# A change to a kernel

A Trainium2 kernel in raw Bass. Each change is traced through the code before it is run; then its result is given, and at the end why.

## The inputs

From the reference program:

~~~python
kernel_name = 'mk_conv_attn_hybrid_d2_conv_nhwc256_8cb289'
~~~

The reference program's inputs, by name, type and shape:

~~~text
x: float32 [8, 32, 32, 256]
L0_conv_conv_w: float32 [3, 3, 256, 192]
L0_conv_conv_b: float32 [192]
L0_conv_qkv_w: float32 [256, 192]
L0_conv_qkv_b: float32 [192]
L0_conv_attn_w: float32 [64, 64]
L0_conv_attn_b: float32 [64]
L0_conv_key_rel_w: float32 [63, 8]
L0_conv_key_rel_h: float32 [63, 8]
L1_attn_W_q: float32 [256, 128]
L1_attn_W_k: float32 [256, 128]
L1_attn_W_v: float32 [256, 128]
L1_attn_W_o: float32 [128, 256]
L1_attn_b_o: float32 [256]
L1_ffn_Wr: float32 [256, 8]
L1_ffn_br: float32 [8]
L1_ffn_W1: float32 [8, 256, 512]
L1_ffn_b1: float32 [8, 512]
L1_ffn_W2: float32 [8, 512, 256]
L1_ffn_b2: float32 [8, 256]
L1_ffn_gamma: float32 [256]
L1_ffn_beta: float32 [256]
~~~

## The kernel

This version passes the check below. Parts that the changes do not touch are left out, as marked.

~~~python
import concourse.bass as bass
from concourse import mybir
from contextlib import ExitStack
f32 = mybir.dt.float32
f32r = mybir.dt.float32r
ALU = mybir.AluOpType
ACT = mybir.ActivationFunctionType
AX = mybir.AxisListType
P = 128
B, H, W, C = 8, 32, 32, 256
TOK = H * W
TT = TOK // P
KC = C // P
# ... lines 14 to 18 left out
HALF = TOK // 2
# ... lines 20 to 24 left out
E, F, TOPK = 8, 512, 2
FC = F // P
FIRST = B // 2
def bits(ap):
    return ap.bitcast(f32)
# ... lines 30 to 43 left out
def convolutions(nc, x, conv_w, conv_b, qkv_w, qkv_b, rel_w, rel_h, q_all, bd_hi, bd_lo, hl, rel_stored, mixT_d, kq_d, rel_d, va_d):
    with ExitStack() as ctx:
        sb = lambda name, shape, dt=f32: ctx.enter_context(nc.sbuf_tensor(name, shape, dt))
        sem = lambda name: ctx.enter_context(nc.semaphore(name))
        ident = sb("c_ident", [P, P])
# ... lines 49 to 64 left out
        own = sb("c_own", [P, 2, GROUPS, HG])
# ... lines 66 to 84 left out
        vT = sb("c_vT", [P, TOK])
# ... lines 86 to 88 left out
        w_loaded, w_split, consts = sem("c_w_loaded"), sem("c_w_split"), sem("c_consts")
# ... lines 90 to 108 left out
        before = lambda b: FIRST * len(UNITS) + (b - FIRST) * len(UNITS_REL) if later(b) else b * len(UNITS)
# ... lines 110 to 118 left out
        def rel_bank(u):
            return acc[u][:].rearrange("p (i b n) -> p i b n", i=4, b=FIRST)
# ... lines 121 to 130 stand in the diff
            def _(sp):
                def load(p):
# ... lines 133 to 152 left out
                def image(b, ahead):
# ... lines 154 to 163 left out
                    sp.dma_start(mixT_d[b, 1, 0:CONV_OUT - P], cst[0:CONV_OUT - P, 1, :]).then_inc(cst_stored, 16)
# ... lines 165 to 168 left out
                    if later(b):
                        sp.wait_ge(unit_read[bank(b, "rel", RU - 1)], read(b, "rel", RU - 1))
# ... lines 171 to 179 stand in the diff
                sp.wait_ge(va_stored, 16 * GROUPS * (B + 1))
            @block.gpsimd
            def _(pool):
# ... lines 183 to 462 left out
def attention(nc, q_all, bd_hi, bd_lo, shared, first_stored, kq_d, rel_d, va_d, att_d, w1, w2, w_d):
# ... lines 464 to 468 left out
    with ExitStack() as ctx:
        sb = lambda name, shape, dt=f32: ctx.enter_context(nc.sbuf_tensor(name, shape, dt))
        sem = lambda name: ctx.enter_context(nc.semaphore(name))
        ident = sb("a_ident", [P, P])
# ... lines 473 to 476 left out
        nmax = sb("a_nmax", [P, HG, TT])
        mrow = sb("a_mrow", [2 * TT, HG // 2, P], f32r)
        sm = [ctx.enter_context(nc.psum_tensor(f"a_sm{i}", [P, TOK], f32)) for i in range(2)]
        made = sem("a_made")
        built = [sem(f"a_built{i}") for i in range(BUFS)]
        loaded = [sem(f"a_loaded{i}") for i in range(BUFS)]
# ... lines 483 to 597 left out
            def _(sp):
                load_queries(sp, 0, 0)
                sp.wait_ge(built[0], 1)
                load_keys(sp, 0, 0)
                sp.wait_ge(first_stored, 32 * len(RELS))
                load_queries(sp, 1, 1)
                sp.wait_ge(built[1], 1)
                load_keys(sp, 1, 1)
                for r, (wh, g) in enumerate(RELS):
                    sp.wait_ge(rel_lo, RU * (r + 1))
                    for part in range(2):
                        sp.dma_start(rel_d[FIRST:B, g, wh, part].rearrange("b p n -> p b n"), bits(hl[r % 2][:, part])).then_inc(rel_stored[r], 16)
                maxima(sp, 0, 0, True)
                for stored in rel_stored:
                    sp.wait_ge(stored, 32)
            @block.gpsimd
            def _(pool):
                nc.gpsimd.memset(ones_hot[:], 0.0)
                pool.drain()
                xs, ys = [[0, H // 2], [-1, W]], [[-1, H // 2], [0, W]]
                for base, pattern in ((ROW_W[0], xs), (ROW_W[1], xs), (ROW_H[0], ys), (ROW_H[1], ys), (ROW_M, [[0, HALF]])):
                    nc.gpsimd.affine_select(out=ones_hot[:], in_=ones_hot[:], compare_op=ALU.not_equal, fill=1.0, base=-base,
                                            pattern=pattern, channel_multiplier=1)
                    pool.drain()
                nc.gpsimd.sem_inc(made, 1)
                make_identity(nc, pool, ident[:], made)
                for n in range(2):
                    double_queries(pool, n, n)
            @block.scalar
            def _(act):
                for r, (wh, g) in enumerate(RELS):
                    if r == 1:
                        act.wait_ge(made, 1)
                        for h in range(HG):
                            last = nc.scalar.activation(kf[1][:, h].rearrange("p (a n) -> p a n", a=2), both_halves, ACT.Copy)
                        last.then_inc(built[1], 1)
                        act.wait_ge(first_stored, 32 * len(RELS))
                    elif r:
                        act.wait_ge(rel_stored[r - 2], 32)
                    for n in range(RU):
                        act.wait_ge(rel_done, r * RU + n + 1)
                        nc.scalar.activation(rel_target(hl[r % 2][:, 0], wh, n), rel_ps[n % BANKS][:], ACT.Copy).then_inc(rel_hi, 1)
            @block.vector
            def _(dve):
                dve.wait_ge(made, 1)
                for h in range(HG):
                    last = nc.vector.tensor_copy(kf[0][:, h].rearrange("p (a n) -> p a n", a=2), both_halves)
                last.then_inc(built[0], 1)
                for what, i, n in order:
                    if what == "rel":
                        dve.wait_ge(rel_hi, i * RU + n + 1)
                        wh = RELS[i][0]
                        nc.vector.tensor_tensor(rel_target(hl[i % 2][:, 1], wh, n), rel_ps[n % BANKS][:],
                                                rel_target(bits(hl[i % 2][:, 0]), wh, n), ALU.subtract).then_inc(rel_lo, 1)
                    elif what == "logits":
                        logits_max(dve, 0, n, 0, n)
                    else:
                        first_pass_maxima(dve, 0, True, i)
# ... lines 656 to 684 left out
        probs = bits(shared[:])
# ... lines 686 to 688 left out
        with nc.Block() as block:
# ... lines 690 to 705 left out
                def period(n, j, more, ahead):
                    if ahead:
                        load(n + 2, (j + 2) % BUFS)
                    if not (isinstance(n, int) and n == 0):
                        store(n - 1)
                    if more:
                        maxima(sp, n + 1, (j + 1) % BUFS, ahead)
# ... lines 713 to 762 left out
                def period(n, j, more, ahead):
                    for u in range(NS):
                        t, h, half = u // (2 * HG), u // 2 % HG, u % 2
                        act.wait_ge(st_done, n * NS + u + 1)
                        if h == half == 0:
                            act.wait_ge(pv_done, n * 2 * TT + 2 * t + 2)
                        nc.scalar.activation(probs[:, t % 2, h, half * HALF:(half + 1) * HALF], st[half][:], ACT.Exp
                                             ).then_inc(exp_done, 1)
                        if u in (3, 7) and not (isinstance(n, int) and n == 0):
                            copy_out(n - 1, u // 4)
# ... lines 773 to 776 left out
            def _(dve):
                def period(n, j, more, ahead):
                    if more:
                        first_pass_maxima(dve, n + 1, ahead)
                all_groups(dve, period)
            @block.tensor
            def _(pe):
# ... lines 784 to 818 left out
                pe.sem_inc(exp_done, 2)
                pe.sem_inc(pv_done, 4)
                pe.sem_inc(out_ready, 2)
# ... lines 822 to 828 stand in the diff
        sem = lambda name: ctx.enter_context(nc.semaphore(name))
        QT = TT // 2
        ident = sb("b_ident", [P, P])
# ... lines 832 to 852 left out
        vT32 = sb("b_vT32", [P, HALF])
        v_sb = [sb(f"b_v{s}", [P, TT, U]) for s in range(2)]
        nmax, ssum, rsum = sb("b_nmax", [P, TT]), sb("b_ssum", [P, TT]), sb("b_rsum", [P, TT])
# ... lines 856 to 867 stand in the diff
        sums_loaded = [sem(f"b_sums_loaded{i}") for i in range(2)]
        sums_inv, sums_stored = sem("b_sums_inv"), sem("b_sums_stored")
# ... lines 870 to 877 left out
        s_done, max_ready, exp_done = sem("b_s_done"), sem("b_max_s"), sem("b_exp_done")
# ... lines 879 to 886 stand in the diff
        HI_STEPS = B_STEPS[2:]
# ... lines 888 to 909 left out
        def period(b, s, before, after):
            steps = []
            for i in range(TT):
                steps.append(("scores", i, b, s))
                steps += [(what, k, b + d, s if d == 0 else 1 - s) for what, k, d in BETWEEN[i]
                          if d == 0 or (d == 1 and after) or (d == -1 and before)]
            return steps
# ... lines 917 to 926 stand in the diff
        pair = lambda t: slice(2 * t, 2 * t + 2)
# ... lines 928 to 930 left out
        with nc.Block() as block:
            @block.sync
            def _(sp):
# ... lines 934 to 953 left out
                def load_x(n, s, j, wait=True):
# ... lines 955 to 957 left out
                    sp.dma_start(xb[s][:, j * QT:(j + 1) * QT, :], x_v[n, :, j * QT:(j + 1) * QT, :]).then_inc(x_loaded[j], 16)
                def store_t(n, j):
                    sp.wait_ge(c_read, n * NCS + c_at("out", 2 * j + 1) + 2)
                    sp.nop(nofuse=True)
                    sp.dma_start(t_v[n, :, j * QT:(j + 1) * QT, :], t_sb[j][:]).then_inc(t_stored[j], 16)
                def store_v(n, j):
# ... lines 964 to 971 stand in the diff
                        if after:
# ... lines 973 to 998 left out
                    load_sums(b)
# ... lines 1000 to 1006 stand in the diff
                    sp.wait_ge(x_loaded[j], 16)
                    load_x(1, 1, j, False)
                sp.wait_ge(sums_stored, 32)
                for j in range(2):
# ... lines 1011 to 1029 stand in the diff
                nc.gpsimd.memset(wp[:], 0.0).then_inc(consts, 1)
                make_identity(nc, pool, ident[:], consts)
                def run(steps):
                    for what, k, n, s in steps:
                        if what == "var":
                            pool.wait_ge(var_ready, n * 2 + k + 1)
                            nc.gpsimd.tensor_tensor(rstd[:, k], var[:, k], power[:], ALU.pow).then_inc(rstd_ready, 1)
                        if what == "vvar":
                            pool.wait_ge(vart_ready, n * 2 + k + 1)
                            nc.gpsimd.tensor_tensor(rstdt[:, k], vart[:, k], power[:], ALU.pow).then_inc(rstdt_ready, 1)
                all_images(pool, run)
            @block.scalar
            def _(act):
                def run(steps):
                    for what, k, n, s in steps:
# ... lines 1045 to 1067 left out
                        elif what == "grow":
                            j, i = k // QT, k % QT
                            nc.scalar.activation(xb[s][:, k, :], xb[s][:, k, :], ACT.Identity, bias=shift[s][:, j, i:i + 1],
                                                 scale=grow[s][:, j, i:i + 1]).then_inc(grown_ready, 1)
# ... lines 1072 to 1079 left out
                        elif what == "v":
                            act.wait_ge(a_done, n * NA + a_at("v", k) + 1)
                            nc.scalar.activation(vT32[:], a_ps[:], ACT.Copy).then_inc(a_read, 1)
                        elif what == "vt":
                            act.wait_ge(a_done, n * NA + a_at("vt", k) + 1)
                            nc.scalar.activation(v_sb[s][:, k * QT:(k + 1) * QT, :], a_ps[:].rearrange("p (t u) -> p t u", u=U),
                                                 ACT.Copy).then_inc(a_read, 1)
                        elif what == "turn":
# ... lines 1088 to 1098 stand in the diff
                    for h in range(HG):
                        act.dma_start(wp[32 * h:32 * h + DH, g], attn_w[(g * HG + h) * DH:(g * HG + h + 1) * DH]).then_inc(proj_loaded, 16)
                act.dma_start(pb[DK:P], attn_b.rearrange("(p a) -> p a", a=1)).then_inc(proj_loaded, 16)
                for i, w in enumerate((w_q, w_k, w_v)):
                    act.dma_start(w_st[:, :, i], w.rearrange("(k p) u -> p k u", p=P)).then_inc(w_loaded, 16)
                act.dma_start(wo[:], w_o).then_inc(w_loaded, 16)
                act.dma_start(bo[:], b_o.rearrange("(a c) -> a c", a=1).to_broadcast([P, C])).then_inc(w_loaded, 16)
# ... lines 1106 to 1109 left out
            def _(dve):
                def spread(buf, st, m, v, ready):
# ... lines 1112 to 1120 left out
                def run(steps):
                    for what, k, n, s in steps:
# ... lines 1123 to 1165 left out
                        elif what == "out":
# ... lines 1167 to 1170 left out
                            for t in range(2 * k, 2 * k + 2):
                                last = nc.vector.scalar_tensor_tensor(t_sb[k // 2][:, t % QT, :], by_tile(c_ps[:])[:, t % 2, :], rsum[:, t:t + 1],
# ... lines 1173 to 1182 left out
            def _(pe):
# ... lines 1184 to 1263 left out
                pe.sem_inc(exp_done, 1)
                pe.sem_inc(pT_ready, 1)
                pe.sem_inc(o_read, 1)
                pe.sem_inc(a_read, 1)
                pe.sem_inc(b_read, 1)
                pe.sem_inc(c_read, 1)
# ... lines 1270 to 1350 stand in the diff
        sem = lambda name: ctx.enter_context(nc.semaphore(name))
        HT = TT // 2
        UNITS = 2 * TOPK * FC
        LATE = 3
        HB = 4
        GB = 4
# ... lines 1357 to 1367 stand in the diff
        v_lo = [sb(f"x_v_lo{s}", [P, KC, TOK], f32r) for s in range(2)]
        t_sb = sb("x_t", [P, HT, C])
        hid = [sb(f"x_hid{i}", [P, HALF]) for i in range(GB)]
        h_hi = [sb(f"x_h_hi{i}", [P, HALF], f32r) for i in range(HB)]
        h_lo = [sb(f"x_h_lo{i}", [P, HALF], f32r) for i in range(HB)]
        z = sb("x_z", [P, KC, HALF])
        zt = sb("x_zt", [P, HT, C])
        st6, mv = sb("x_st6", [P, HT, 6]), sb("x_mv", [P, HT, 2])
        var, rstd, shift = sb("x_var", [P, HT]), sb("x_rstd", [P, HT]), sb("x_shift", [P, HT])
# ... lines 1377 to 1383 stand in the diff
        h_done, hid_ready, hhi_ready, h_split, y_done = (sem(f"x_{n}") for n in ("h_done", "hid_s", "hhi_s", "h_split", "y_done"))
        z_ready, turned, power_ready = sem("x_z_s"), sem("x_turned"), sem("x_power_s")
        var_ready, rstd_ready, shift_ready, normed_ready, out_ready, out_stored = (
            sem(f"x_{n}") for n in ("var_s", "rstd_s", "shift_s", "normed_s", "out_s", "out_stored"))
        def period(b, s, before, after):
# ... lines 1389 to 1402 left out
                    steps.append(("split", k - UNITS + 4, b + 1, 1 - s))
            return steps
# ... lines 1405 to 1421 stand in the diff
                out_v = out.rearrange("b h w c -> b (h w) c").rearrange("b (t p) c -> b p t c", p=P)
                t_v = t_d.rearrange("b (t p) c -> b p t c", p=P)
# ... lines 1424 to 1458 stand in the diff
                    sp.nop(nofuse=True)
                    sp.dma_start(out_v[n, :, j * HT:(j + 1) * HT, :], t_sb[:]).then_inc(out_stored, 16)
                def image(b, s, before, after):
                    if after:
                        load_experts(b + 1, 1 - s)
                    if before:
                        store(b - 1, 1)
# ... lines 1466 to 1481 stand in the diff
                def run(steps):
                    for what, k, n, s in steps:
                        if what == "shift":
                            pool.wait_ge(var_ready, n * 2 + k + 1)
                            nc.gpsimd.tensor_tensor(rstd[:], var[:], power[:], ALU.pow).then_inc(rstd_ready, 1)
                nc.gpsimd.memset(power[:], -0.5)
                make_identity(nc, pool, ident[:], consts)
                all_images(pool, run)
            @block.scalar
            def _(act):
# ... lines 1492 to 1498 stand in the diff
                        if what == "hidden":
                            j, e, f = unit(k)
# ... lines 1501 to 1518 stand in the diff
                row = lambda r: r[:].rearrange("p (a c) -> p a c", a=1).to_broadcast([P, HT, C])
                def run(steps):
                    for what, k, n, s in steps:
# ... lines 1522 to 1536 stand in the diff
                            dve.wait_ge(turned, n * 2 + k)
                            for c in range(KC):
                                last = nc.vector.scalar_tensor_tensor(z[:, c, :], y_ps[k][c][:], b2w[s][:, c:c + 1], vT[s][:, c, half(k)],
                                                                      ALU.add, ALU.add)
# ... lines 1541 to 1553 left out
                        if what == "norm":
                            dve.wait_ge(rows_loaded, 32)
                            dve.wait_ge(t_loaded, n * 32 + k * 16 + 16)
                            nc.vector.tensor_tensor(t_sb[:], t_sb[:], row(bet), ALU.add)
                        if what == "final":
                            dve.wait_ge(normed_ready, n * 2 + k + 1)
# ... lines 1560 to 1565 stand in the diff
                def run(steps):
                    for what, k, n, s in steps:
# ... lines 1568 to 1581 left out
                        if what == "expert":
# ... lines 1583 to 1588 left out
                            first, last = e + f == 0, e == TOPK - 1 and f == FC - 1
# ... lines 1590 to 1594 left out
                        if what == "turn":
                            pe.wait_ge(z_ready, n * 2 + k + 3)
                            pe.wait_ge(normed_ready, n * 2 + k)
                            for i in range(HT):
                                for c in range(KC):
                                    m = nc.tensor.transpose(by_tile(i)[:, tile(c)], z[:, c, tile(i)], ident[:])
                            m.then_inc(turned, 1)
                pe.sem_inc(hid_ready, 2)
                pe.sem_inc(h_split, GB)
# ... lines 1604 to 1610 stand in the diff
    _operands["conv"] = operands
def attention_phase(nc, *operands):
    _operands["attention"] = operands
def self_attention_phase(nc, *operands):
    _operands["self_attention"] = operands
def router_phase(nc, *operands):
    _operands["router"] = operands
def expert_phase(nc, w1, b1, w2, b2, gamma, beta, t_d, vT_d, wts_d, idx_d, out):
    x, conv_w, conv_b, qkv_w, qkv_b, rel_w, rel_h = _operands["conv"][:7]
# ... lines 1620 to 1625 stand in the diff
          nc.sbuf_tensor("p_bd_lo", [P, 2, GROUPS, REL * HG], f32r) as bd_lo,
# ... lines 1627 to 1635 stand in the diff
def build(nc, a, out):
    def scratch(name, shape, dt=f32):
        return nc.dram_tensor(name, shape, dt, kind="Internal").ap()
    mixT_d = scratch("mixT_d", (B, KC, P, TOK))
# ... lines 1640 to 1642 left out
    att_d = scratch("att_d", (B, GROUPS, P, TOK))
    rsum_d = scratch("rsum_d", (B, GROUPS, HG, TOK))
    t_d = scratch("t_d", (B, TOK, C))
    vT_d = scratch("vT_d", (B, KC, P, TOK))
    vsum_d = scratch("vsum_d", (B, P, KC, TT // 2))
    wts_d, idx_d = scratch("wts_d", (B, TOPK)), scratch("idx_d", (B, TOPK), mybir.dt.uint32)
    with (nc.sbuf_tensor("shared", [P, 2, FIRST, TOK], f32r) as shared,
          nc.sbuf_tensor("q_all", [P, B, TOK], f32r) as q_all,
          nc.sbuf_tensor("bd_hi", [P, 2, GROUPS, REL * HG], f32r) as bd_hi,
          nc.sbuf_tensor("bd_lo", [P, 2, GROUPS, REL * HG], f32r) as bd_lo,
          nc.semaphore("rel_first_stored") as first_stored):
# ... lines 1654 to 1674 left out
~~~

## The check

Each version is built for the chip and then run in the instruction-level simulator with its race detector on. The run must end, and the outputs must be finite and agree with the reference within bounds. A version can fail by a data race, a semaphore race, a deadlock, NaN or inf, wrong values, a read of memory that it has not written, or a refusal by the build. The simulator fills memory that was never written with NaN and refuses most reads of bytes that still belong to an earlier tile. The race detector takes semaphore waits and drains, with what follows from them, as order. Queue order serves between TensorE's matmuls and transposes, except in the row-tile case below; on another engine it does not order a compute instruction's write after an earlier compute instruction's read, whatever the distance. It also counts as data races, when nothing orders them, two engines on one PSUM bank and 32-partition quadrant, reads included; two matmuls from different row tiles of one tiling mode into one bank and quadrant; and two Pool instructions in which different Q7 cores both read or both write the same 16 partitions, the cores being counted from each operand's start partition. A wait on an engine's compute instruction covers its earlier compute instructions. Most reads of SBUF or PSUM bytes last written under another tensor's name are refused, padding included.

## Change 1, to the kernel above

~~~diff
--- before.py
+++ after.py
@@ -121,10 +121,7 @@
         def image_rows(ap):
             return ap.rearrange("p (y x) -> p y x", x=W)
         def all_images(eng, image):
-            with eng.Fori(0, FIRST, 2) as b:
-                image(b, 0, True)
-                image(b + 1, 1, True)
-            for b in range(FIRST, B):
+            for b in range(B):
                 image(b, b % 2, b + 1 < B)
         with nc.Block() as block:
             @block.sync
@@ -171,9 +168,7 @@
                         wh, g = (b - FIRST) % 2, (b - FIRST) // 2
                         for part in range(2):
                             sp.dma_start(rel_d[0:FIRST, g, wh, part].rearrange("b p n -> p b n"), bits(hl[:, part])).then_inc(rel_stored, 16)
-                with sp.Fori(0, FIRST) as b:
-                    image(b, True)
-                for b in range(FIRST, B):
+                for b in range(B):
                     image(b, b + 2 < B)
                 sp.wait_ge(kq_stored, KQ_DMAS * 16 * (B + 1))
                 sp.wait_ge(cst_stored, 32 * (B + 1))
@@ -822,7 +817,8 @@
                 all_groups(pe, period)
                 for half in range(2):
                     weighted(NG - 1, (NG - 1) % BUFS, TT - 1, half)
-def self_attention(nc, x, attn_w, attn_b, w_q, w_k, w_v, w_o, b_o, mixT_d, att_d, rsum_d, t_d, vT_d, vsum_d):
+def self_attention(nc, x, attn_w, attn_b, w_q, w_k, w_v, w_o, b_o, mixT_d, att_d, rsum_d, t_d, vT_d,
+                   w_r, b_r, b1, b2, bias_d, t_sb, v2T, vsum, wr, br, t_stored, vT_stored, router_loaded, bias_stored):
     with ExitStack() as ctx:
         sb = lambda name, shape, dt=f32: ctx.enter_context(nc.sbuf_tensor(name, shape, dt))
         ps = lambda name, n: ctx.enter_context(nc.psum_tensor(name, [P, n], f32))
@@ -856,12 +852,9 @@
         probs = [sb(f"b_probs{i}", [P, TOK]) for i in range(2)]
         pT = [sb(f"b_pT{i}", [P, TT, 2 * P]) for i in range(2)]
         oT = [sb(f"b_oT{i}", [P, 2 * P]) for i in range(2)]
-        t_sb = [sb(f"b_t{j}", [P, QT, C]) for j in range(2)]
         st6t, mvt = sb("b_st6t", [P, QT, 6]), sb("b_mvt", [P, QT, 2])
         vart, rstdt = (sb(f"b_{n}", [P, 2, QT]) for n in ("vart", "rstdt"))
         v2 = sb("b_v2", [P, QT, C])
-        v2T = sb("b_v2T", [P, KC, HALF])
-        vsum = sb("b_vsum", [P, KC, TT // 2])
         s_ps, pT_ps, o_ps = ps("b_s_ps", TOK), ps("b_pT_ps", TOK), ps("b_o_ps", 2 * P)
         a_ps, b_ps, c_ps = ps("b_a_ps", 2 * C), ps("b_b_ps", HALF), ps("b_c_ps", 2 * C)
         consts, proj_loaded, w_loaded, w_split = sem("b_consts"), sem("b_proj_loaded"), sem("b_w_loaded"), sem("b_w_split")
@@ -879,8 +872,6 @@
         pT_done, pT_ready = sem("b_pT_done"), sem("b_pT_s")
         o_done, o_read = sem("b_o_done"), sem("b_o_read")
         vart_ready, rstdt_ready, v_ready = (sem(f"b_{n}_s") for n in ("vart", "rstdt", "v"))
-        t_stored = [sem(f"b_t_stored{j}") for j in range(2)]
-        vT_stored, vsum_stored = sem("b_vT_stored"), sem("b_vsum_stored")
         A_STEPS = [("mix", 0), ("mix", 1), ("mix", 2), ("mix", 3), ("ut", 0), ("ut", 1), ("v", 0), ("vt", 0),
                    ("ut", 2), ("ut", 3), ("v", 1), ("vt", 1)]
         B_STEPS = [("proj", 0), ("proj", 1), ("q", 0), ("k", 0), ("q", 1), ("k", 1)]
@@ -917,10 +908,8 @@
         def all_images(eng, run):
             run([(what, k, 0, 0) for what, k in FRONT])
             run(period(0, 0, False, True))
-            with eng.Fori(1, B - 1, 2) as b:
-                run(period(b, 1, True, True))
-                run(period(b + 1, 0, True, True))
-            run(period(B - 1, 1, True, False))
+            for b in range(1, B):
+                run(period(b, b % 2, True, b + 1 < B))
             run([(what, k, B - 1, 1) for slot in BETWEEN for what, k, d in slot if d == -1])
         half = lambda j: slice(j * HALF, (j + 1) * HALF)
         tile = lambda t: slice(t * P, (t + 1) * P)
@@ -964,8 +953,6 @@
                     sp.wait_ge(c_read, n * NCS + c_at("turn", 2 * j + 1) + 2)
                     sp.nop(nofuse=True)
                     sp.dma_start(vT_v[n, :, :, half(j)], v2T[:]).then_inc(vT_stored, 16)
-                    if j == 1:
-                        sp.dma_start(vsum_d[n], vsum[:]).then_inc(vsum_stored, 16)
                 def image(b, s, before, after, ahead):
                     if before:
                         store_v(b - 1, 0)
@@ -1000,7 +987,6 @@
                 for stored in t_stored:
                     sp.sem_inc(stored, 16)
                 sp.sem_inc(vT_stored, 16)
-                sp.sem_inc(vsum_stored, 16)
                 sp.wait_ge(sums_inv, 2)
                 sp.dma_start(rsum_d[1:B].rearrange("b g h (j c) -> (g h j) b c", j=16), rs[:, 1:B]).then_inc(sums_stored, 16)
                 for j in range(2):
@@ -1011,19 +997,18 @@
                     load_att(1, j)
                 load_mix(1)
                 image(0, 0, False, True, True)
-                with sp.Fori(1, B - 3, 2) as b:
-                    image(b, 1, True, True, True)
-                    image(b + 1, 0, True, True, True)
-                image(B - 3, 1, True, True, True)
-                image(B - 2, 0, True, True, False)
+                sp.dma_start(wr[:], w_r.rearrange("(c p) e -> p c e", p=P)).then_inc(router_loaded, 16)
+                sp.dma_start(br[:], b_r.rearrange("(a e) -> a e", a=1).to_broadcast([B, E])).then_inc(router_loaded, 16)
+                with nc.allow_non_contiguous_dma(reason="biases of all experts, turned once"):
+                    for e in range(E):
+                        sp.dma_start(bias_d[e, :, 0:FC], b1[e].rearrange("(c p) -> p c", p=P)).then_inc(bias_stored, 16)
+                        sp.dma_start(bias_d[e, :, FC:FC + KC], b2[e].rearrange("(c p) -> p c", p=P)).then_inc(bias_stored, 16)
+                for b in range(1, B - 1):
+                    image(b, b % 2, True, True, b + 2 < B)
                 image(B - 1, 1, True, False, False)
                 store_v(B - 1, 0)
                 store_t(B - 1, 1)
                 store_v(B - 1, 1)
-                for stored in t_stored:
-                    sp.wait_ge(stored, 16 * (B + 1))
-                sp.wait_ge(vT_stored, 16 * (2 * B + 1))
-                sp.wait_ge(vsum_stored, 16 * (B + 1))
             @block.gpsimd
             def _(pool):
                 nc.gpsimd.memset(power[:], -0.5)
@@ -1088,11 +1073,9 @@
                             act.wait_ge(c_done, n * NCS + c_at("turn", k) + 1)
                             if k % 2 == 0:
                                 act.wait_ge(vT_stored, n * 32 + 16 * (k // 2) + 16)
-                            if k == 0:
-                                act.wait_ge(vsum_stored, n * 16 + 16)
                             for c in range(KC):
                                 last = nc.scalar.activation(v2T[:, c, cols(k % 2)], by_chunk(c_ps[:])[:, c], ACT.Copy,
-                                                            accum_out=vsum[:, c, k:k + 1])
+                                                            accum_out=vsum[:, n, c, k:k + 1])
                             last.then_inc(c_read, 1)
                 act.wait_ge(consts, 2)
                 for g in range(GROUPS):
@@ -1270,81 +1253,8 @@
                 pe.wait_ge(consts, 2)
                 pe.wait_ge(proj_loaded, 16 * (NH + 1))
                 all_images(pe, run)
-def router(nc, w_r, b_r, vsum_d, wts_d, idx_d):
+def experts(nc, gamma, beta, t_d, vT_d, w_d, bias_d, vsum, wr, br, t_stored, vT_stored, router_loaded, bias_stored, out):
     CAPACITY = float(-(-B * TOK * 5 // (4 * E)))
-    with ExitStack() as ctx:
-        sb = lambda name, shape, dt=f32: ctx.enter_context(nc.sbuf_tensor(name, shape, dt))
-        sem = lambda name: ctx.enter_context(nc.semaphore(name))
-        parts = sb("r2_parts", [P, B, KC, TT // 2])
-        vm = sb("r2_vm", [P, KC, B])
-        wr = sb("r2_wr", [P, KC, E])
-        br = sb("r2_br", [B, E])
-        ones = sb("r2_ones", [B, B])
-        lg, rw, scale = sb("r2_lg", [B, E]), sb("r2_rw", [B, E]), sb("r2_scale", [B, E])
-        nmax, total = sb("r2_nmax", [B, 1]), sb("r2_total", [B, 1])
-        best, idx = sb("r2_best", [B, 8]), sb("r2_idx", [B, 8], mybir.dt.uint32)
-        wts = sb("r2_wts", [B, TOPK])
-        logits = ctx.enter_context(nc.psum_tensor("r2_logits", [B, E], f32))
-        loads = ctx.enter_context(nc.psum_tensor("r2_loads", [B, E], f32))
-        loaded, made, vm_ready, logits_done = sem("r2_loaded"), sem("r2_made"), sem("r2_vm_s"), sem("r2_logits_done")
-        max_ready, exp_ready, rw_ready, loads_done = sem("r2_max_s"), sem("r2_exp_s"), sem("r2_rw_s"), sem("r2_loads_done")
-        chosen, stored = sem("r2_chosen"), sem("r2_stored")
-        with nc.Block() as block:
-            @block.sync
-            def _(sp):
-                sp.dma_start(parts[:].rearrange("p b c f -> p b (c f)"), vsum_d.rearrange("b p c f -> p b (c f)")).then_inc(loaded, 16)
-                sp.dma_start(wr[:], w_r.rearrange("(c p) e -> p c e", p=P)).then_inc(loaded, 16)
-                sp.dma_start(br[:], b_r.rearrange("(a e) -> a e", a=1).to_broadcast([B, E])).then_inc(loaded, 16)
-                sp.wait_ge(chosen, 1)
-                sp.dma_start(wts_d, wts[:]).then_inc(stored, 16)
-                sp.dma_start(idx_d, idx[:, 0:TOPK]).then_inc(stored, 16)
-                sp.wait_ge(stored, 32)
-            @block.scalar
-            def _(act):
-                for i, (out, in_) in enumerate(((rw, lg), (rw, lg), (wts, best[:, 0:TOPK]))):
-                    act.wait_ge(max_ready, i + 1)
-                    nc.scalar.activation(out[:], in_ if i == 2 else in_[:], ACT.Exp, bias=nmax[:], accum_out=total[:]
-                                         ).then_inc(exp_ready, 1)
-            @block.vector
-            def _(dve):
-                def softmax(out, in_, i):
-                    nc.vector.tensor_reduce(nmax[:], in_, axis=AX.X, op=ALU.max, negate=True).then_inc(max_ready, 1)
-                    dve.wait_ge(exp_ready, i + 1)
-                    nc.vector.reciprocal(total[:], total[:])
-                    dve.drain()
-                    return nc.vector.tensor_scalar(out, out, total[:], None, ALU.mult)
-                nc.vector.memset(ones[:], 1.0).then_inc(made, 1)
-                dve.wait_ge(loaded, 48)
-                nc.vector.tensor_reduce(vm[:].rearrange("p c b -> p b c"), parts[:], axis=AX.X, op=ALU.add).then_inc(vm_ready, 1)
-                dve.wait_ge(logits_done, 1)
-                nc.vector.scalar_tensor_tensor(lg[:], logits[:], 1.0 / TOK, br[:], ALU.mult, ALU.add)
-                dve.drain()
-                softmax(rw[:], lg[:], 0).then_inc(rw_ready, 1)
-                dve.wait_ge(loads_done, 1)
-                nc.vector.tensor_scalar(scale[:], loads[:], float(TOK), None, ALU.mult)
-                dve.drain()
-                nc.vector.reciprocal(scale[:], scale[:])
-                dve.drain()
-                nc.vector.tensor_scalar(scale[:], scale[:], CAPACITY, 1.0, ALU.mult, ALU.min)
-                dve.drain()
-                nc.vector.tensor_tensor(lg[:], rw[:], scale[:], ALU.mult)
-                dve.drain()
-                softmax(rw[:], lg[:], 1)
-                dve.drain()
-                nc.vector.max(best[:], rw[:])
-                dve.drain()
-                nc.vector.max_index(idx[:], best[:], rw[:])
-                softmax(wts[:], best[:, 0:TOPK], 2).then_inc(chosen, 1)
-            @block.tensor
-            def _(pe):
-                pe.wait_ge(vm_ready, 1)
-                for c in range(KC):
-                    m = nc.tensor.matmul(logits[:], vm[:, c, :], wr[:, c, :], start=c == 0, stop=c == KC - 1)
-                m.then_inc(logits_done, 1)
-                pe.wait_ge(made, 1)
-                pe.wait_ge(rw_ready, 1)
-                nc.tensor.matmul(loads[:], ones[:], rw[:], start=True, stop=True).then_inc(loads_done, 1)
-def experts(nc, b1, b2, gamma, beta, t_d, vT_d, wts_d, idx_d, w_d, out):
     with ExitStack() as ctx:
         sb = lambda name, shape, dt=f32: ctx.enter_context(nc.sbuf_tensor(name, shape, dt))
         ps = lambda name, n: ctx.enter_context(nc.psum_tensor(name, [P, n], f32))
@@ -1357,11 +1267,15 @@
         ident = sb("x_ident", [P, P])
         gam, bet = sb("x_gam", [P, C]), sb("x_bet", [P, C])
         power = sb("x_power", [P, HT])
-        idx = sb("x_idx", [1, TOPK], mybir.dt.uint32)
+        vm = sb("x_vm", [P, KC, B])
+        ones = sb("x_ones", [B, P])
+        lg, rw, scale = sb("x_lg", [B, E]), sb("x_rw", [B, E]), sb("x_scale", [B, E])
+        nmax, total = sb("x_nmax", [B, 1]), sb("x_total", [B, 1])
+        best, idx = sb("x_best", [B, 8]), sb("x_idx", [B, 8], mybir.dt.uint32)
+        wrow, diag = sb("x_wrow", [B, TOPK]), sb("x_diag", [B, B, TOPK])
+        wts = sb("x_wts", [P, B, TOPK])
         w = [sb(f"x_w{s}", [P, TOPK, 4, 2, F], f32r) for s in range(2)]
-        b1_sb = [sb(f"x_b1{s}", [P, TOPK, FC]) for s in range(2)]
-        b2_sb = [sb(f"x_b2{s}", [P, TOPK, KC]) for s in range(2)]
-        wts = [sb(f"x_wts{s}", [P, TOPK]) for s in range(2)]
+        bias = [sb(f"x_bias{s}", [P, TOPK, FC + KC]) for s in range(2)]
         b2w = [sb(f"x_b2w{s}", [P, KC]) for s in range(2)]
         vT = [sb(f"x_vT{s}", [P, KC, TOK]) for s in range(2)]
         v_hi = [sb(f"x_v_hi{s}", [P, KC, TOK], f32r) for s in range(2)]
@@ -1377,7 +1291,12 @@
         h_ps = [ps(f"x_h_ps{i}", HALF) for i in range(2)]
         y_ps = [[ps(f"x_y_ps{j}{c}", HALF) for c in range(KC)] for j in range(2)]
         z_ps = [ps(f"x_z_ps{i}", 2 * C) for i in range(2)]
-        consts, idx_loaded, small_loaded, v_loaded = (sem(f"x_{n}") for n in ("consts", "idx_l", "small_l", "v_l"))
+        logits, loads, spread = z_ps[0][0:B, 0:E], z_ps[0][0:B, C:C + E], z_ps[1][:, 0:B * TOPK]
+        vm_ready, logits_done, max_ready, exp_ready = (sem(f"x_{n}") for n in ("vm_s", "logits_done", "max_s", "exp_s"))
+        rw_ready, loads_done, chosen, diag_ready, spread_done = (sem(f"x_{n}") for n in ("rw_s", "loads_done", "chosen", "diag_s", "spread_done"))
+        wts_ready = sem("x_wts_s")
+        consts = sem("x_consts")
+        small_loaded, v_loaded = [sem(f"x_small_l{s}") for s in range(2)], [sem(f"x_v_l{s}") for s in range(2)]
         w_loaded = [[sem(f"x_w_loaded{s}{i}") for i in range(2 * TOPK)] for s in range(2)]
         rows_loaded, t_loaded = sem("x_rows_l"), sem("x_t_l")
         vhi_ready, v_split = sem("x_vhi_s"), sem("x_v_split")
@@ -1405,17 +1324,15 @@
         def all_images(eng, run):
             run([("split", c, 0, 0) for c in range(KC)])
             run(period(0, 0, False, True))
-            with eng.Fori(1, B - 1, 2) as b:
-                run(period(b, 1, True, True))
-                run(period(b + 1, 0, True, True))
-            run(period(B - 1, 1, True, False))
+            for b in range(1, B):
+                run(period(b, b % 2, True, b + 1 < B))
             run([("expert", UNITS - LATE + k, B - 1, 1) for k in range(LATE)])
             run([(what, 1, B - 1, 1) for what in ("sum", "turn", "stats", "shift", "norm", "final")])
         half = lambda j: slice(j * HALF, (j + 1) * HALF)
         tile = lambda t: slice(t * P, (t + 1) * P)
         unit = lambda k: (k // (UNITS // 2), k // FC % TOPK, k % FC)
         by_tile = lambda i: z_ps[i // 2][:, i % 2 * C:(i % 2 + 1) * C]
-        SMALL = 16 * (2 * TOPK + 1)
+        SMALL = 16 * TOPK
         with nc.Block() as block:
             @block.sync
             def _(sp):
@@ -1424,35 +1341,26 @@
                 def load_tokens(n, s, first=False):
                     if not first:
                         sp.wait_ge(z_ready, n * 2)
-                        sp.nop(nofuse=True)
-                    sp.dma_start(vT[s][:], vT_d[n].rearrange("c p n -> p c n")).then_inc(v_loaded, 16)
-                    sp.dma_start(wts[s][:], wts_d[n].rearrange("(a k) -> a k", a=1).to_broadcast([P, TOPK])).then_inc(small_loaded, 16)
+                    if n == B - 1:
+                        sp.wait_ge(vT_stored, 16 * (2 * B + 1))
+                    sp.dma_start(vT[s][:], vT_d[n].rearrange("c p n -> p c n")).then_inc(v_loaded[s], 16)
                 def load_experts(n, s, first=False):
-                    sp.dma_start(idx[:], idx_d[n].rearrange("(a k) -> a k", a=1)).then_inc(idx_loaded, 16)
-                    if first:
-                        load_tokens(n, s, first)
-                    sp.wait_ge(idx_loaded, n * 16 + 16)
-                    sp.nop(nofuse=True)
-                    chosen = [sp.value_load(idx[0:1, k:k + 1], min_val=0, max_val=E - 1) for k in range(TOPK)]
+                    chosen_here = [sp.value_load(idx[n:n + 1, k:k + 1], min_val=0, max_val=E - 1) for k in range(TOPK)]
                     if not first:
                         sp.wait_ge(y_done, n * UNITS - UNITS + HB)
-                        sp.nop(nofuse=True)
-                    for k, e in enumerate(chosen):
+                    for k, e in enumerate(chosen_here):
                         for second in range(2):
                             sp.dma_start(bits(w[s][:, k, 2 * second:2 * second + 2]), w_d[e, :, 2 * second:2 * second + 2]
                                          ).then_inc(w_loaded[s][2 * k + second], 16)
+                            if second == 0:
+                                sp.dma_start(bias[s][:, k], bias_d[e]).then_inc(small_loaded[s], 16)
                     if not first:
-                        sp.wait_ge(small_loaded, n * SMALL)
-                        sp.nop(nofuse=True)
                         load_tokens(n, s)
-                    with nc.allow_non_contiguous_dma(reason="biases of an expert, a word per partition"):
-                        for k, e in enumerate(chosen):
-                            sp.dma_start(b1_sb[s][:, k], b1[e].rearrange("(c p) -> p c", p=P)).then_inc(small_loaded, 16)
-                            sp.dma_start(b2_sb[s][:, k], b2[e].rearrange("(c p) -> p c", p=P)).then_inc(small_loaded, 16)
                 def load_t(n, j, first=False):
                     if not first:
                         sp.wait_ge(out_stored, n * 32 + j * 16)
-                        sp.nop(nofuse=True)
+                    if n == B - 1:
+                        sp.wait_ge(t_stored[j], 16 * (B + 1))
                     sp.dma_start(t_sb[:], t_v[n, :, j * HT:(j + 1) * HT, :]).then_inc(t_loaded, 16)
                 def store(n, j):
                     sp.wait_ge(out_ready, n * 2 + j + 2)
@@ -1466,16 +1374,20 @@
                         load_t(b, 0)
                     store(b, 0)
                     load_t(b, 1)
+                load_tokens(0, 0, first=True)
+                sp.wait_ge(bias_stored, 16 * 2 * E)
+                sp.wait_ge(chosen, 1)
                 load_experts(0, 0, first=True)
                 load_t(0, 0, first=True)
                 sp.dma_start(gam[:], gamma.rearrange("(a c) -> a c", a=1).to_broadcast([P, C])).then_inc(rows_loaded, 16)
                 sp.dma_start(bet[:], beta.rearrange("(a c) -> a c", a=1).to_broadcast([P, C])).then_inc(rows_loaded, 16)
                 image(0, 0, False, True)
-                with sp.Fori(1, B - 2, 2) as b:
-                    image(b, 1, True, True)
-                    image(b + 1, 0, True, True)
-                image(B - 1, 1, True, False)
+                for b in range(1, B):
+                    image(b, b % 2, True, b + 1 < B)
                 store(B - 1, 1)
+                for stored in t_stored:
+                    sp.wait_ge(stored, 16 * (B + 1))
+                sp.wait_ge(vT_stored, 16 * (2 * B + 1))
                 sp.wait_ge(out_stored, 32 * B)
             @block.gpsimd
             def _(pool):
@@ -1492,7 +1404,7 @@
                 def run(steps):
                     for what, k, n, s in steps:
                         if what == "split":
-                            act.wait_ge(v_loaded, n * 16 + 16)
+                            act.wait_ge(v_loaded[s], n // 2 * 16 + 16)
                             if not (isinstance(n, int) and n == 0):
                                 act.wait_ge(y_done, n * UNITS - UNITS + HB)
                             nc.scalar.activation(v_hi[s][:, k], vT[s][:, k], ACT.Copy).then_inc(vhi_ready, 1)
@@ -1501,18 +1413,24 @@
                             act.wait_ge(h_done, n * UNITS + k + 1)
                             act.wait_ge(h_split, n * UNITS + k + 1)
                             if k == 0:
-                                act.wait_ge(small_loaded, n * SMALL + SMALL)
-                            nc.scalar.activation(hid[k % GB][:], h_ps[k % 2][:], ACT.Gelu, bias=b1_sb[s][:, e, f:f + 1]
+                                act.wait_ge(small_loaded[s], (n // 2 + 1) * SMALL)
+                            if k == n == 0:
+                                act.wait_ge(wts_ready, 1)
+                            nc.scalar.activation(hid[k % GB][:], h_ps[k % 2][:], ACT.Gelu, bias=bias[s][:, e, f:f + 1]
                                                  ).then_inc(hid_ready, 1)
                             act.drain()
                             act.wait_ge(y_done, n * UNITS + k + 1)
-                            nc.scalar.activation(h_hi[k % HB][:], hid[k % GB][:], ACT.Copy, scale=wts[s][:, e:e + 1]).then_inc(hhi_ready, 1)
+                            nc.scalar.activation(h_hi[k % HB][:], hid[k % GB][:], ACT.Copy, scale=wts[:, n, e:e + 1]).then_inc(hhi_ready, 1)
                         if what == "norm":
                             act.wait_ge(shift_ready, n * 2 + k + 1)
                             act.wait_ge(out_ready, n * 2 + k + 1)
                             for i in range(HT):
                                 last = nc.scalar.activation(zt[:, i, :], by_tile(i), ACT.Identity, bias=shift[:, i:i + 1], scale=rstd[:, i:i + 1])
                             last.then_inc(normed_ready, 1)
+                for i, (probs, in_) in enumerate(((rw, lg[:]), (rw, lg[:]), (wrow, best[:, 0:TOPK]))):
+                    act.wait_ge(max_ready, i + 1)
+                    nc.scalar.activation(probs[:], in_, ACT.Exp, bias=nmax[:], accum_out=total[:]).then_inc(exp_ready, 1)
+                nc.scalar.preload_act_table_set("gelu_and_others")
                 all_images(act, run)
             @block.vector
             def _(dve):
@@ -1522,15 +1440,15 @@
                         if what == "split":
                             dve.wait_ge(vhi_ready, n * KC + k + 1)
                             nc.vector.tensor_tensor(v_lo[s][:, k], vT[s][:, k], bits(v_hi[s][:, k]), ALU.subtract).then_inc(v_split, 1)
-                            if k == 0:
-                                dve.wait_ge(small_loaded, n * SMALL + SMALL)
-                                nc.vector.tensor_scalar(b2w[s][:], b2_sb[s][:, 0], wts[s][:, 0:1], None, ALU.mult)
+                            if k == KC - 1:
+                                dve.wait_ge(small_loaded[s], (n // 2 + 1) * SMALL)
+                                nc.vector.tensor_scalar(b2w[s][:], bias[s][:, 0, FC:FC + KC], wts[:, n, 0:1], None, ALU.mult)
                                 dve.drain()
-                                nc.vector.scalar_tensor_tensor(b2w[s][:], b2_sb[s][:, 1], wts[s][:, 1:2], b2w[s][:], ALU.mult, ALU.add)
+                                nc.vector.scalar_tensor_tensor(b2w[s][:], bias[s][:, 1, FC:FC + KC], wts[:, n, 1:2], b2w[s][:], ALU.mult, ALU.add)
                         if what == "hidden":
                             j, e, f = unit(k)
                             dve.wait_ge(hhi_ready, n * UNITS + k + 1)
-                            nc.vector.scalar_tensor_tensor(h_lo[k % HB][:], hid[k % GB][:], wts[s][:, e:e + 1], bits(h_hi[k % HB][:]),
+                            nc.vector.scalar_tensor_tensor(h_lo[k % HB][:], hid[k % GB][:], wts[:, n, e:e + 1], bits(h_hi[k % HB][:]),
                                                            ALU.mult, ALU.subtract).then_inc(h_split, 1)
                         if what == "sum":
                             dve.wait_ge(y_done, n * UNITS + (k + 1) * (UNITS // 2) + HB)
@@ -1560,6 +1478,41 @@
                             nc.vector.tensor_tensor(zt[:], zt[:], row(gam), ALU.mult)
                             dve.drain()
                             nc.vector.tensor_tensor(t_sb[:], t_sb[:], zt[:], ALU.add).then_inc(out_ready, 1)
+                def softmax(probs, in_, i):
+                    nc.vector.tensor_reduce(nmax[:], in_, axis=AX.X, op=ALU.max, negate=True).then_inc(max_ready, 1)
+                    dve.wait_ge(exp_ready, i + 1)
+                    nc.vector.reciprocal(total[:], total[:])
+                    dve.drain()
+                    return nc.vector.tensor_scalar(probs, probs, total[:], None, ALU.mult)
+                nc.vector.tensor_reduce(vm[:].rearrange("p c b -> p b c"), vsum[:], axis=AX.X, op=ALU.add).then_inc(vm_ready, 1)
+                nc.vector.memset(ones[:], 1.0)
+                dve.wait_ge(logits_done, 1)
+                nc.vector.scalar_tensor_tensor(lg[:], logits, 1.0 / TOK, br[:], ALU.mult, ALU.add)
+                dve.drain()
+                softmax(rw[:], lg[:], 0).then_inc(rw_ready, 1)
+                dve.wait_ge(loads_done, 1)
+                nc.vector.tensor_scalar(scale[:], loads, float(TOK), None, ALU.mult)
+                dve.drain()
+                nc.vector.reciprocal(scale[:], scale[:])
+                dve.drain()
+                nc.vector.tensor_scalar(scale[:], scale[:], CAPACITY, 1.0, ALU.mult, ALU.min)
+                dve.drain()
+                nc.vector.tensor_tensor(lg[:], rw[:], scale[:], ALU.mult)
+                dve.drain()
+                softmax(rw[:], lg[:], 1)
+                dve.drain()
+                nc.vector.max(best[:], rw[:])
+                dve.drain()
+                nc.vector.max_index(idx[:], best[:], rw[:]).then_inc(chosen, 1)
+                softmax(wrow[:], best[:, 0:TOPK], 2)
+                dve.wait_ge(consts, 1)
+                dve.drain()
+                own = ident[0:B, 0:B].rearrange("b (c a) -> b c a", a=1).to_broadcast([B, B, TOPK])
+                nc.vector.tensor_tensor(diag[:], wrow[:].rearrange("b (a k) -> b a k", a=1).to_broadcast([B, B, TOPK]), own, ALU.mult
+                                        ).then_inc(diag_ready, 1)
+                dve.wait_ge(spread_done, 1)
+                nc.vector.tensor_copy(wts[:].rearrange("p b k -> p (b k)"), spread).then_inc(wts_ready, 1)
+                dve.drain()
                 all_images(dve, run)
             @block.tensor
             def _(pe):
@@ -1604,7 +1557,16 @@
                 pe.sem_inc(y_done, HB)
                 pe.sem_inc(z_ready, 2)
                 pe.sem_inc(out_ready, 1)
+                pe.wait_ge(router_loaded, 32)
+                pe.wait_ge(vm_ready, 1)
+                for c in range(KC):
+                    m = nc.tensor.matmul(logits, vm[:, c, :], wr[:, c, :], start=c == 0, stop=c == KC - 1)
+                m.then_inc(logits_done, 1)
+                pe.wait_ge(rw_ready, 1)
+                nc.tensor.matmul(loads, ones[:, 0:B], rw[:], start=True, stop=True).then_inc(loads_done, 1)
                 pe.wait_ge(consts, 1)
+                pe.wait_ge(diag_ready, 1)
+                nc.tensor.matmul(spread, ones[:], diag[:].rearrange("b c k -> b (c k)"), start=True, stop=True).then_inc(spread_done, 1)
                 all_images(pe, run)
 _operands = {}
 def conv_phase(nc, *operands):
@@ -1620,6 +1582,9 @@
     mixT_d, kq_d, rel_d, va_d = _operands["conv"][12:]
     att_d = _operands["attention"][8]
     w_d = nc.dram_tensor("w_d", (E, P, 4, 2, F), f32, kind="Internal").ap()
+    bias_d = nc.dram_tensor("bias_d", (E, P, FC + KC), f32, kind="Internal").ap()
+    w_r, b_r = _operands["router"][:2]
+    HT = TT // 2
     with (nc.sbuf_tensor("p_shared", [P, 2, FIRST, TOK], f32r) as shared,
           nc.sbuf_tensor("p_q_all", [P, B, TOK], f32r) as q_all,
           nc.sbuf_tensor("p_bd_hi", [P, 2, GROUPS, REL * HG], f32r) as bd_hi,
@@ -1627,9 +1592,17 @@
           nc.semaphore("p_first_stored") as first_stored):
         convolutions(nc, x, conv_w, conv_b, qkv_w, qkv_b, rel_w, rel_h, q_all, bd_hi, bd_lo, shared, first_stored, mixT_d, kq_d, rel_d, va_d)
         attention(nc, q_all, bd_hi, bd_lo, shared, first_stored, kq_d, rel_d, va_d, att_d, w1, w2, w_d)
-    self_attention(nc, *_operands["self_attention"])
-    router(nc, *_operands["router"])
-    experts(nc, b1, b2, gamma, beta, t_d, vT_d, wts_d, idx_d, w_d, out)
+    with (nc.sbuf_tensor("p_t0", [P, HT, C], f32) as t0, nc.sbuf_tensor("p_t1", [P, HT, C], f32) as t1,
+          nc.sbuf_tensor("p_v2T", [P, KC, HALF], f32) as v2T,
+          nc.sbuf_tensor("p_vsum", [P, B, KC, TT // 2], f32) as vsum,
+          nc.sbuf_tensor("p_wr", [P, KC, E], f32) as wr, nc.sbuf_tensor("p_br", [B, E], f32) as br,
+          nc.semaphore("p_t_stored0") as t_stored0, nc.semaphore("p_t_stored1") as t_stored1,
+          nc.semaphore("p_vT_stored") as vT_stored, nc.semaphore("p_router_loaded") as router_loaded,
+          nc.semaphore("p_bias_stored") as bias_stored):
+        t_stored = [t_stored0, t_stored1]
+        self_attention(nc, *_operands["self_attention"][:-1], w_r, b_r, b1, b2, bias_d, [t0, t1], v2T, vsum, wr, br,
+                       t_stored, vT_stored, router_loaded, bias_stored)
+        experts(nc, gamma, beta, t_d, vT_d, w_d, bias_d, vsum, wr, br, t_stored, vT_stored, router_loaded, bias_stored, out)
 _INS = ["x"] + ["L0_conv_" + n for n in ("conv_w", "conv_b", "qkv_w", "qkv_b", "attn_w", "attn_b", "key_rel_w", "key_rel_h")] + \
     ["L1_attn_" + n for n in ("W_q", "W_k", "W_v", "W_o", "b_o")] + \
     ["L1_ffn_" + n for n in ("Wr", "br", "W1", "b1", "W2", "b2", "gamma", "beta")]
~~~

### Trace

1. Hunks in order.
- Convolution and its SP queue: `Fori` over the first four images becomes `range(B)`.
- `self_attention`: takes `t_sb`, `v2T`, `vsum`, `wr`, `br` and semaphores from outside. Its loops are unrolled, the vsum store and the closing waits go, and router and bias DMAs are added. `vsum` gains an image index.
- `router`: removed as a phase, with its waits `loaded`, `stored` and `made`.
- `experts`: router tensors, PSUM views in `z_ps`, `bias[s]`, one `wts`, per-slot `small_loaded` and `v_loaded`, an unrolled loop, final waits, the router on ACT, DVE and PE.
- `expert_phase`: `bias_d`, outer allocations, new calls.

2. Are the unrolled trips the old ones?
- Convolution gave `image(b,0,True)`, `image(b+1,1,True)`. Now b=0 gives (0,True), b=3 gives (1,True), b=7 gives (1,False). The slots agree.
- SP's `b + 2 < B` is True for b=0..5, as before.
- `later(b)` and the definitions near it are left out. If it tested only for a Python integer, b=0..3 would now take the later branch. The printed lines do not settle it.
- Self-attention SP: b=1..6 with slot b%2; ahead is True at 5 and False at 6, matching `image(B - 3, 1, True, True, True)` and `image(B - 2, 0, True, True, False)`.
- Experts: b=7 gives s=1 and after False.

3. Do the arguments line up? `_operands["self_attention"][:-1]` drops `vsum_d` and leaves 13 operands through `vT_d`. Then w_r, b_r, b1, b2, bias_d, [t0, t1], v2T, vsum, wr, br and four semaphores follow the signature. The call of `experts` also follows its signature. `HT` = 4 equals QT, so the shapes of `t_sb` hold.

4. Without the closing waits, can experts read unwritten DRAM, or reuse the buffer of a store in flight?
- `vT_stored` starts at 16. Image 7's turn at k=0 waits for 7·32+16 = 240, the preset plus 14 stores, so images 0..6 have landed before ACT leaves the phase.
- Image 7 is guarded by `sp.wait_ge(vT_stored, 16 * (2 * B + 1))` = 272 = 16+16·16.
- For t, image 7 is guarded at 16·9 = 144 = 16+8·16 per half. Images 0..6 rest on the wait of the "out" step before `t_sb[j]` is refilled, which lies in left-out lines. A single buffer per half needs that wait.
- The sources of the stores in flight are `p_t0`, `p_t1` and `p_v2T`, which outlive both phases. No `x_` tensor takes their bytes.

5. Is `vsum` fully written? Turn k runs 0..3, c 0..1, n 0..7, each into `vsum[:, n, c, k:k+1]`; the shape [P,8,2,4] is covered. The old code reused one cell per image, so `accum_out` overwrites. SP's last `store_v(B - 1, 1)` waits for `c_read` of the last turn, and the phase boundary lies between that and DVE's reduction. The reduction gives [P,8,2] into the rearranged `vm`, as the old router did.

6. Bias and router loads. Two DMAs make `router_loaded` 32, and PE waits 32 before its first use of `wr`. DVE reads `br` after `logits_done`, which PE raises after that wait. `bias_stored` gets 16 DMAs, 256, and SP waits `16 * 2 * E` = 256 before reading `bias_d`. Columns 0:4 and 4:6 fill all six. The full count means landed data, as the Trainium skill's DMA page on the increment of 16 states.

7. Router chain on DVE and ACT, by hand.
- vm raises `vm_ready`; PE writes logits in `z_ps[0]` columns 0..7; DVE reads them after `logits_done`, drains, reduces and raises `max_ready` 1.
- ACT writes `rw` and `total`; DVE waits `exp_ready` 1, takes the reciprocal, drains, scales and raises `rw_ready`.
- PE reads `ones` and `rw`. The memset of `ones` stands before the instruction that raises `rw_ready`, so it is covered.
- Loads go to the same bank, columns 256..263. Is DVE still reading logits there? No, that read is before `rw_ready`. `start=True` clears bits only, and logits are already consumed, so the PSUM page's zero-region rule does no harm.
- Second softmax: ACT overwrites `rw` after `max_ready` 2. PE's read is covered by `loads_done`, DVE's reads by drains.
- Third: `best` is drained before the reduction. `total` was last read by a DVE instruction followed by drains. ACT writes `wrow` and DVE scales it and drains.

8. Is the spread right and legal? `diag[b,c,k] = wrow[b,k]·ident[b,c]`, summed over b by `ones` [8,128] against [8,16], gives wrow[c,k] on all 128 partitions. DVE waits `consts`, PE waits `diag_ready`. The output is `z_ps[1]`, 16 columns. DVE's copy precedes its first sum, which precedes the first transpose through `z_ready`. PSUM holds 2+4+2 = 8 banks.
- `wts` for DVE itself: the drain after the copy. For ACT: `if k == n == 0` waits `wts_ready` before the first scaled copy.

9. Slot reuse of `bias[s]`. For n=2, SP waits `y_done` 2·16−16+4 = 20, preset 4 plus image 0's 16 units. The last unit needs `h_split`, behind ACT's Gelu reads and DVE's b2w reads of image 0. The middle trip n=4 waits 52, images 0..2; n=7 waits 100, images 0..5. `small_loaded[s]` waits are 32, 32, 64, …, 128 at n=7, with two DMAs of 16 per image: exact. The next increments start only after those waits passed, so no foreign increment meets them. `v_loaded[s]` is 16 at n=0 and 1, and 64 at n=7. `vT[s]` is refilled after `z_ready` 2n, which covers both sums of n−2.

10. Does b2w moving to `k == KC - 1` hurt? Its drain between the two writes stays. The sum reads it after `y_done`, which depends on later DVE `h_split` instructions, so the write is complete. The old sum's read is ordered through `turned`, waited by DVE before the next image's split.

11. Can a queue stall?
- PE presets `y_done`, `z_ready` and `out_ready` before the router waits.
- SP waits `bias_stored` and `chosen`; DVE raises `chosen` before needing SP.
- DVE's split at n=0 waits for 32 on slot 0, issued after `chosen`.
- SP at `load_experts(b + 1)` then waits for both sums of b−1. Those need `load_t(b - 1, 1)`, issued already in the previous image. No cycle.

12. Build risks. `sp.value_load(idx[n:n + 1, …])` reads partition n instead of 0. It is a sequencer load, not a compute operand, and the Trainium skill does not give a start-partition rule for it. Loads traced on SP rise from 8 to 16, and the register policy is unseen. `preload_act_table_set("gelu_and_others")` is a new call, and Gelu's set carries Identity and Copy as filler. The dropped `nop` lines stood after waits whose targets could be register values; now the targets are integers. Expert SBUF is roughly 165 KiB, far from the limit; self-attention grows by about 0.3 KiB.

13. Weighing. No printed line yields a fault. The riskiest new access is experts' read of `vT_d` and `t_d` with stores outstanding, closed by `if n == B - 1` with 272 and 144, and for earlier images by ACT's `vT_stored` wait. What remains open is `later` on integers below FIRST, the unseen t wait, and the builder's registers. The forecast is a pass.

Verdict before the run: it passes the check (chance of passing: 77 in 100).

### Result

The version passed the check. It also gave the right result on a Trainium2 chip.

## Why change 1 passed

A near version failed with a semaphore race:

~~~text
SemaphoreRace: SP (I-18425) increments semaphore 226:x_v_l from 16 to 32 and is not ordered after Activation (I-18867)'s wait for it >= 16, which can be met by SP (I-18321) (incremented it to 16) and also by this update: on hardware the wait may pass after either.
~~~

From that version to this one:

~~~diff
--- before.py
+++ after.py
@@ -1296,5 +1296,6 @@
         rw_ready, loads_done, chosen, diag_ready, spread_done = (sem(f"x_{n}") for n in ("rw_s", "loads_done", "chosen", "diag_s", "spread_done"))
         wts_ready = sem("x_wts_s")
-        consts, small_loaded, v_loaded = (sem(f"x_{n}") for n in ("consts", "small_l", "v_l"))
+        consts = sem("x_consts")
+        small_loaded, v_loaded = [sem(f"x_small_l{s}") for s in range(2)], [sem(f"x_v_l{s}") for s in range(2)]
         w_loaded = [[sem(f"x_w_loaded{s}{i}") for i in range(2 * TOPK)] for s in range(2)]
         rows_loaded, t_loaded = sem("x_rows_l"), sem("x_t_l")
@@ -1343,5 +1344,5 @@
                     if n == B - 1:
                         sp.wait_ge(vT_stored, 16 * (2 * B + 1))
-                    sp.dma_start(vT[s][:], vT_d[n].rearrange("c p n -> p c n")).then_inc(v_loaded, 16)
+                    sp.dma_start(vT[s][:], vT_d[n].rearrange("c p n -> p c n")).then_inc(v_loaded[s], 16)
                 def load_experts(n, s, first=False):
                     chosen_here = [sp.value_load(idx[n:n + 1, k:k + 1], min_val=0, max_val=E - 1) for k in range(TOPK)]
@@ -1353,5 +1354,5 @@
                                          ).then_inc(w_loaded[s][2 * k + second], 16)
                             if second == 0:
-                                sp.dma_start(bias[s][:, k], bias_d[e]).then_inc(small_loaded, 16)
+                                sp.dma_start(bias[s][:, k], bias_d[e]).then_inc(small_loaded[s], 16)
                     if not first:
                         load_tokens(n, s)
@@ -1404,5 +1405,5 @@
                     for what, k, n, s in steps:
                         if what == "split":
-                            act.wait_ge(v_loaded, n * 16 + 16)
+                            act.wait_ge(v_loaded[s], n // 2 * 16 + 16)
                             if not (isinstance(n, int) and n == 0):
                                 act.wait_ge(y_done, n * UNITS - UNITS + HB)
@@ -1413,5 +1414,5 @@
                             act.wait_ge(h_split, n * UNITS + k + 1)
                             if k == 0:
-                                act.wait_ge(small_loaded, n * SMALL + SMALL)
+                                act.wait_ge(small_loaded[s], (n // 2 + 1) * SMALL)
                             if k == n == 0:
                                 act.wait_ge(wts_ready, 1)
@@ -1441,5 +1442,5 @@
                             nc.vector.tensor_tensor(v_lo[s][:, k], vT[s][:, k], bits(v_hi[s][:, k]), ALU.subtract).then_inc(v_split, 1)
                             if k == KC - 1:
-                                dve.wait_ge(small_loaded, n * SMALL + SMALL)
+                                dve.wait_ge(small_loaded[s], (n // 2 + 1) * SMALL)
                                 nc.vector.tensor_scalar(b2w[s][:], bias[s][:, 0, FC:FC + KC], wts[:, n, 0:1], None, ALU.mult)
                                 dve.drain()
~~~

The easiest break is SP running one image ahead of ACT. In `load_experts(1, 1)`, `sp.wait_ge(y_done, n * UNITS - UNITS + HB)` asks for 4 and `sp.wait_ge(z_ready, n * 2)` for 2. PE's `sem_inc` presets meet both, so once `chosen` is raised SP may issue image 1's token load while ACT is still in the last router softmax.

The near version put both loads on one `x_v_l`. SP's I-18425 raises it from 16 to 32, unordered after ACT's I-18867, a wait for 16 meant for I-18321, and SP does not wait for I-18321's increment before it either. The deciding rule is in the message: the wait may pass after either. The Trainium skill's DMA page gives the mechanism: engine completions of a later DMA can fill the count while the earlier one is incomplete.

Here `.then_inc(v_loaded[s], 16)` puts image 1 on another semaphore. Slot 0 next rises at n=2, after `y_done` 20 and `z_ready` 4, the preset plus all of image 0, so ACT's image 0 wait has passed. `small_loaded[s]` closes the likely same fault: image 1's bias loads need only `y_done` 4 (not run as a separate failure).

The passing kernel before the change also shared `v_loaded`. It had `sp.wait_ge(small_loaded, n * SMALL)` before the load, but no printed line orders that after ACT's wait, and whether it orders the load after the previous image's `v_loaded` increment is not shown; what protected it is unresolved.

The trace in hindsight. Step 9 decided it: "The next increments start only after those waits passed". Recounted, `y_done` 20, 52 and 100, `small_loaded[s]` up to 128 and `v_loaded[s]` 64 at n=7 all hold. It did not say that image 1's loads pass on presets alone, the reason for one semaphore per slot.

One slip, in step 3: "four semaphores"; there are four arguments but five semaphores, since `t_stored` is a list of two. Another, harmless, is in step 11: the sums of b−1 do not need `load_t(b - 1, 1)`, because only the "norm" step waits for `t_loaded` and that of half 1 comes after both sums. The conclusion stands, since that load is issued earlier anyway.

Step 2 rested on the unseen `later`, step 4 on the unseen `t_stored` wait, and step 10 partly on left-out `turned` waits. The pass shows that these, the 16 register loads, `preload_act_table_set` and the partition-n `value_load` held in this run; the correct chip run agrees.

To carry over. When DMAs of successive images share a completion semaphore, put the presets into the issuing queue's waits for the first trips and check that the next increment is ordered after the consumer's earlier wait or after the increments which that wait counted; otherwise one cure, taken here, is to give each in-flight slot its own semaphore.
